# Moving two more experts of the mixture layer from the DMA scatter path to the one-hot matmul path

A Trainium2 kernel in raw Bass, reviewed for correctness before it was run.

## The reference

~~~python
import numpy as np
import jax
import jax.numpy as jnp
def _softmax(x, axis=-1):
    return jax.nn.softmax(x, axis=axis)
def _gelu(x):
    return jax.nn.gelu(x, approximate=True)
def _silu(x):
    return jax.nn.silu(x)
def _sigmoid(x):
    return jax.nn.sigmoid(x)
def _layernorm(x, axis=-1, eps=1e-05):
    m = jnp.mean(x, axis=axis, keepdims=True)
    v = jnp.var(x, axis=axis, keepdims=True)
    return (x - m) / jnp.sqrt(v + eps)
def _scatter_add(tgt, idx, src, axis=0):
    return tgt.at[idx].add(src)
def _segment_sum(src, seg, n):
    return jax.ops.segment_sum(src, seg, n)
kernel_name = 'mk_macaron_d2_jaxref_r8_dedac5'
def setup_inputs(seed: int=0):
    np.random.seed(seed)
    _w = jnp.asarray
    def _L0_attn_setup():
        import jax, jax.numpy as jnp
        import numpy as np
        B, S, D = (2, 256, 128)
        NH, KVH = (16, 4)
        HD = D // NH
        ROPE_BASE = 10000.0
        def rotate_half(x):
            half = x.shape[-1] // 2
            x1, x2 = (x[..., :half], x[..., half:])
            return jnp.concatenate((-x2, x1), axis=-1)
        def rope_cache(seq_len, head_dim, base, dtype):
            half = head_dim // 2
            inv_freq = 1.0 / base ** (jnp.arange(half, dtype=jnp.float32) / max(1, half))
            t = jnp.arange(seq_len, dtype=jnp.float32)
            freqs = jnp.einsum('i,j->ij', t, inv_freq)
            emb = jnp.concatenate((freqs, freqs), axis=-1)
            cos = jnp.cos(emb)[None, None].astype(dtype)
            sin = jnp.sin(emb)[None, None].astype(dtype)
            return (sin, cos)
        key = jax.random.key(seed)
        ks = jax.random.split(key, 5)
        s = 0.02
        return {'x': jax.random.normal(ks[0], (B, S, D), dtype=jnp.float32), 'Wq': jax.random.normal(ks[1], (D, D), dtype=jnp.float32) * s, 'Wk': jax.random.normal(ks[2], (D, KVH * HD), dtype=jnp.float32) * s, 'Wv': jax.random.normal(ks[3], (D, KVH * HD), dtype=jnp.float32) * s, 'Wo': jax.random.normal(ks[4], (D, D), dtype=jnp.float32) * s}
    _L0_attn_in = _L0_attn_setup()
    def _L0_ffn_setup():
        import jax, jax.numpy as jnp
        import numpy as np
        D_MODEL = 128
        M = 64
        INNER = 16
        key = jax.random.key(seed)
        ks = jax.random.split(key, 9)
        def init(k, shape, fan_in):
            bound = 1.0 / np.sqrt(fan_in)
            return jax.random.uniform(k, shape, jnp.float32, -bound, bound)
        x = jax.random.normal(ks[0], (16, 512, D_MODEL), dtype=jnp.float32)
        Win = init(ks[1], (D_MODEL, M), D_MODEL)
        bin_ = init(ks[2], (M,), D_MODEL)
        W1 = init(ks[3], (M, INNER), 1)
        b1 = init(ks[4], (M, INNER), 1)
        W2 = init(ks[5], (M, INNER), INNER)
        b2 = init(ks[6], (M,), INNER)
        Wout = init(ks[7], (M, D_MODEL), M)
        bout = init(ks[8], (D_MODEL,), M)
        return {'x': x, 'Win': Win, 'bin_': bin_, 'W1': W1, 'b1': b1, 'W2': W2, 'b2': b2, 'Wout': Wout, 'bout': bout}
    _L0_ffn_in = _L0_ffn_setup()
    def _L1_attn_setup():
        import jax, jax.numpy as jnp
        import numpy as np
        B, T, D, P, ALPHA, PR = (4, 512, 128, 64, 4, 64)
        key = jax.random.key(seed)
        ks = jax.random.split(key, 9)
        g = lambda k, shape, scale: jax.random.normal(k, shape, jnp.float32) * scale
        return {'x': jax.random.normal(ks[0], (B, T, D), jnp.float32), 'W_toP': g(ks[1], (D, P), D ** (-0.5)), 'W_U': g(ks[2], (D, P, ALPHA), D ** (-0.5)), 'W_F': g(ks[3], (D, P), D ** (-0.5)), 'W_V': g(ks[4], (P, ALPHA), 1.0), 'W_lam': g(ks[5], (P, PR), P ** (-0.5)), 'B_mat': g(ks[6], (P, PR), P ** (-0.5)), 'C_mat': g(ks[7], (PR, P), PR ** (-0.5)), 'W_fromP': g(ks[8], (P, D), P ** (-0.5))}
    _L1_attn_in = _L1_attn_setup()
    def _L1_ffn_setup():
        import jax, jax.numpy as jnp
        import numpy as np
        NUM_EXPERTS = 8
        EXPERT_CAPACITY = 2.0
        DIM = 128
        HIDDEN_DIM = 512
        key = jax.random.key(seed)
        k_x, k_g, k_w1, k_w2 = jax.random.split(key, 4)
        n, t, d, f, e = (8, 128, DIM, HIDDEN_DIM, NUM_EXPERTS)
        x = jax.random.normal(k_x, (n, t, d), dtype=jnp.float32)
        gate_w = jax.random.normal(k_g, (e, d), dtype=jnp.float32) * 0.02
        w1 = jax.random.normal(k_w1, (e, d, f), dtype=jnp.float32) * 0.02
        w2 = jax.random.normal(k_w2, (e, f, d), dtype=jnp.float32) * 0.02
        return {'x': x, 'gate_w': gate_w, 'w1': w1, 'w2': w2}
    _L1_ffn_in = _L1_ffn_setup()
    _d = {'L0_attn_x': _L0_attn_in['x'], 'L0_attn_Wq': _L0_attn_in['Wq'], 'L0_attn_Wk': _L0_attn_in['Wk'], 'L0_attn_Wv': _L0_attn_in['Wv'], 'L0_attn_Wo': _L0_attn_in['Wo'], 'L0_ffn_Win': _L0_ffn_in['Win'], 'L0_ffn_bin_': _L0_ffn_in['bin_'], 'L0_ffn_W1': _L0_ffn_in['W1'], 'L0_ffn_b1': _L0_ffn_in['b1'], 'L0_ffn_W2': _L0_ffn_in['W2'], 'L0_ffn_b2': _L0_ffn_in['b2'], 'L0_ffn_Wout': _L0_ffn_in['Wout'], 'L0_ffn_bout': _L0_ffn_in['bout'], 'L1_attn_W_toP': _L1_attn_in['W_toP'], 'L1_attn_W_U': _L1_attn_in['W_U'], 'L1_attn_W_F': _L1_attn_in['W_F'], 'L1_attn_W_V': _L1_attn_in['W_V'], 'L1_attn_W_lam': _L1_attn_in['W_lam'], 'L1_attn_B_mat': _L1_attn_in['B_mat'], 'L1_attn_C_mat': _L1_attn_in['C_mat'], 'L1_attn_W_fromP': _L1_attn_in['W_fromP'], 'L1_ffn_gate_w': _L1_ffn_in['gate_w'], 'L1_ffn_w1': _L1_ffn_in['w1'], 'L1_ffn_w2': _L1_ffn_in['w2']}
    _x0 = _d['L0_attn_x']
    _d['L0_attn_x'] = jax.random.normal(jax.random.fold_in(jax.random.key(seed), 1), (16, 512, 128), dtype=_x0.dtype)
    del _x0
    return _d
def reference(L0_attn_x, L0_attn_Wq, L0_attn_Wk, L0_attn_Wv, L0_attn_Wo, L0_ffn_Win, L0_ffn_bin_, L0_ffn_W1, L0_ffn_b1, L0_ffn_W2, L0_ffn_b2, L0_ffn_Wout, L0_ffn_bout, L1_attn_W_toP, L1_attn_W_U, L1_attn_W_F, L1_attn_W_V, L1_attn_W_lam, L1_attn_B_mat, L1_attn_C_mat, L1_attn_W_fromP, L1_ffn_gate_w, L1_ffn_w1, L1_ffn_w2):
    def _L0_attn_ref(x, Wq, Wk, Wv, Wo):
        import jax, jax.numpy as jnp
        import numpy as np
        B, S, D = (2, 256, 128)
        NH, KVH = (16, 4)
        HD = D // NH
        ROPE_BASE = 10000.0
        def rotate_half(x):
            half = x.shape[-1] // 2
            x1, x2 = (x[..., :half], x[..., half:])
            return jnp.concatenate((-x2, x1), axis=-1)
        def rope_cache(seq_len, head_dim, base, dtype):
            half = head_dim // 2
            inv_freq = 1.0 / base ** (jnp.arange(half, dtype=jnp.float32) / max(1, half))
            t = jnp.arange(seq_len, dtype=jnp.float32)
            freqs = jnp.einsum('i,j->ij', t, inv_freq)
            emb = jnp.concatenate((freqs, freqs), axis=-1)
            cos = jnp.cos(emb)[None, None].astype(dtype)
            sin = jnp.sin(emb)[None, None].astype(dtype)
            return (sin, cos)
        bsz, seq_len, _ = x.shape
        scale = HD ** (-0.5)
        q = (x @ Wq).reshape(bsz, seq_len, NH, HD).transpose(0, 2, 1, 3)
        k = (x @ Wk).reshape(bsz, seq_len, KVH, HD).transpose(0, 2, 1, 3)
        v = (x @ Wv).reshape(bsz, seq_len, KVH, HD).transpose(0, 2, 1, 3)
        sin, cos = rope_cache(seq_len, HD, ROPE_BASE, q.dtype)
        q = q * cos + rotate_half(q) * sin
        k = k * cos + rotate_half(k) * sin
        rep = NH // KVH
        k = jnp.repeat(k, rep, axis=1)
        v = jnp.repeat(v, rep, axis=1)
        att = jnp.einsum('bhqd,bhkd->bhqk', q, k) * scale
        causal = jnp.tril(jnp.ones((seq_len, seq_len), dtype=bool))
        att = jnp.where(causal, att, jnp.finfo(att.dtype).min)
        att = jax.nn.softmax(att, axis=-1)
        y = jnp.einsum('bhqk,bhkd->bhqd', att, v)
        y = y.transpose(0, 2, 1, 3).reshape(bsz, seq_len, NH * HD)
        return y @ Wo
    def _L0_ffn_ref(x, Win, bin_, W1, b1, W2, b2, Wout, bout):
        import jax, jax.numpy as jnp
        import numpy as np
        D_MODEL = 128
        M = 64
        INNER = 16
        s = jnp.einsum('btd,dm->btm', x, Win) + bin_
        h = jax.nn.relu(s[..., None] * W1 + b1)
        g = jnp.einsum('btmh,mh->btm', h, W2) + b2
        out = jnp.einsum('btm,md->btd', g, Wout) + bout
        return out
    def _L1_attn_ref(x, W_toP, W_U, W_F, W_V, W_lam, B_mat, C_mat, W_fromP):
        import jax, jax.numpy as jnp
        import numpy as np
        B, T, D, P, ALPHA, PR = (4, 512, 128, 64, 4, 64)
        pre = jnp.einsum('btd,dp->btp', x, W_toP)
        U = jnp.einsum('btd,dpa->btpa', x, W_U)
        Fg = jax.nn.sigmoid(jnp.einsum('btd,dp->btp', x, W_F))
        Y = U * W_V
        t = Y.sum(-1) + pre
        lam = jax.nn.sigmoid(jnp.einsum('btp,pr->btr', Fg, W_lam))
        u_in = jnp.einsum('btp,pr->btr', t, B_mat)
        def step(s, inp):
            l, u = inp
            s = l * s + u
            return (s, s)
        s0 = jnp.zeros((x.shape[0], PR), x.dtype)
        _, s_seq = jax.lax.scan(step, s0, (lam.transpose(1, 0, 2), u_in.transpose(1, 0, 2)))
        s_seq = s_seq.transpose(1, 0, 2)
        t_tilde = t + jnp.einsum('btr,rp->btp', s_seq, C_mat)
        h = jnp.einsum('btp,pd->btd', t_tilde, W_fromP)
        return h
    def _L1_ffn_ref(x, gate_w, w1, w2):
        import jax, jax.numpy as jnp
        import numpy as np
        NUM_EXPERTS = 8
        EXPERT_CAPACITY = 2.0
        DIM = 128
        HIDDEN_DIM = 512
        n, t, d = x.shape
        e = gate_w.shape[0]
        k = int(EXPERT_CAPACITY * t / e)
        scores = jnp.einsum('ntd,ed->nte', x, gate_w)
        probs = jax.nn.softmax(scores, axis=-1)
        g, m = jax.lax.top_k(probs.transpose(0, 2, 1), k)
        batch_idx = jnp.arange(n)[:, None, None]
        xin = x[batch_idx, m]
        h = jnp.einsum('nekd,edf->nekf', xin, w1)
        h = jax.nn.gelu(h, approximate=False)
        h = jnp.einsum('nekf,efd->nekd', h, w2)
        out_tok = g[..., None] * h
        out = jnp.zeros((n, t, d), dtype=x.dtype).at[batch_idx, m].add(out_tok)
        return out
    x = L0_attn_x
    x = x + 0.5 * _L0_ffn_ref(_layernorm(x, axis=-1), L0_ffn_Win, L0_ffn_bin_, L0_ffn_W1, L0_ffn_b1, L0_ffn_W2, L0_ffn_b2, L0_ffn_Wout, L0_ffn_bout)
    x = x + _L0_attn_ref(_layernorm(x, axis=-1), L0_attn_Wq, L0_attn_Wk, L0_attn_Wv, L0_attn_Wo)
    x = x + 0.5 * _L0_ffn_ref(_layernorm(x, axis=-1), L0_ffn_Win, L0_ffn_bin_, L0_ffn_W1, L0_ffn_b1, L0_ffn_W2, L0_ffn_b2, L0_ffn_Wout, L0_ffn_bout)
    x = x + 0.5 * _L1_ffn_ref(_layernorm(x, axis=-1), L1_ffn_gate_w, L1_ffn_w1, L1_ffn_w2)
    x = x + _L1_attn_ref(_layernorm(x, axis=-1), L1_attn_W_toP, L1_attn_W_U, L1_attn_W_F, L1_attn_W_V, L1_attn_W_lam, L1_attn_B_mat, L1_attn_C_mat, L1_attn_W_fromP)
    x = x + 0.5 * _L1_ffn_ref(_layernorm(x, axis=-1), L1_ffn_gate_w, L1_ffn_w1, L1_ffn_w2)
    return x
_drawn_inputs = setup_inputs
def setup_inputs(seed=0):
    import zlib
    import numpy as np
    out = dict(_drawn_inputs(seed))
    spreads = {}
    factors = {'L0_attn_Wq': 8.0,
     'L0_attn_Wk': 8.0,
     'L0_attn_Wv': 5.475,
     'L0_attn_Wo': 5.554,
     'L0_ffn_bin_': 6.747,
     'L1_ffn_gate_w': 8.0,
     'L1_ffn_w1': 8.0,
     'L1_ffn_w2': 8.0}
    for name, (base, spread) in spreads.items():
        noise = np.random.default_rng([zlib.crc32(name.encode()), seed]).standard_normal(out[name].shape)
        drawn = base * np.exp(spread * noise) if base else spread * noise
        out[name] = jnp.asarray(drawn.astype(out[name].dtype))
    for name, factor in factors.items():
        out[name] = (out[name] * factor).astype(out[name].dtype)
    return out
~~~

## The kernel before

This version passed the check below.

Parts that the change does not touch are left out, as marked.

~~~python
from contextlib import ExitStack
import concourse.bass as bass
from concourse import mybir
F32 = mybir.dt.float32
BF16 = mybir.dt.bfloat16
U32 = mybir.dt.uint32
F32R = mybir.dt.float32r
ALU = mybir.AluOpType
ACT = mybir.ActivationFunctionType
AX = mybir.AxisListType
P = 128
NB = 16
T = 512
D = 128
C = T // P
EPS = 1e-5
NH, NKV = 16, 4
HD = D // NH
GH = NH // NKV
SCALE = HD ** -0.5
PARTS = 3
KEPT = [PARTS - j for j in range(PARTS)]
KFIRST = [sum(KEPT[:j]) for j in range(PARTS)]
KQ = sum(KEPT) * HD
KM = KQ + 2
HALF = P // 2
MASKED = -1.0e38
M = 64
INNER = 16
HT = M * INNER // P
HV = {"qkv": 5, "gate": 4}
E = 8
F = 512
FC = F // P
K = 2 * T // E
PR = 64
W = 2
TURNS = NB // W
PACK = [("ident", P), ("win2", P), ("bin2", 1), ("w1p", HT), ("b1p", HT), ("w2p", HT), ("b2p", 1), ("wout2", D), ("pairsum", P),
        ("mhalf", W * C), ("wu", M * 4), ("wtop", M), ("maskf", P), ("self", 2 * P), ("gw", E), ("rowbase", 1),
        ("wq", D), ("wqs", D), ("wk", NKV * HD), ("wks", NKV * HD), ("wv", NKV * HD), ("wo", D)]
PACK_LATE = [("cosq", T), ("sinq", T), ("iota", T)]
# ... lines 43 to 252 left out
def mlp_layer(nc, sem, h, xres, tail_kind, name, x_in=None, constants=None, loads=None, v_all=None,
# ... lines 254 to 257 left out
    with ExitStack() as tmp:
        t = lambda n, s, d: tmp.enter_context(nc.sbuf_tensor(f"{name}_{n}", s, d))
        s = lambda n: sem(f"{name}_{n}")
        bank = lambda n: tmp.enter_context(nc.psum_tensor(f"{name}_{n}_ps", [P, T], F32))
# ... lines 262 to 280 left out
        if qkv:
            KR = NKV * HD
            TILES = [(f"q{b}", P) for b in range(W)] + [("k", W * KR)]
            NT = len(TILES)
            OUT = [16] * W + [16 * W * PARTS]
# ... lines 286 to 294 left out
            EARLY, LATE = range(NT), range(NT, NT + 2)
# ... lines 296 to 632 left out
LA = 3
X_TILES = [[(0, j, 0)] for j in range(GH)] + [[(1, j, 0), (3, j, 384)] for j in range(GH)] + \
          [[(2, i, 0), (2, i + 2, 256)] for i in range(GH // 2)]
NX = len(X_TILES)
S_TILES = [(3, (0, 1)), (3, (2, 3)), (2, (0, 1)), (2, (2, 3)), (1, (0, 1, 2, 3)), (0, (0, 1, 2, 3))]
NS = len(S_TILES)
S_AFTER = {0: 0, 2: 1, 3: 2, 5: 3, 6: 4, 8: 5}
NG = NKV // 2
DEN = 2 * HD
WEIGH = {1: (0,), 4: (1,), 7: (2, 3)}
ROWS_AT, OUTPUT_AT, MISC_AT, PARTS_AT = 4, 7, 9, 7
def attention(nc, sem, h, xres, loads, v_all, next_norm):
    m_dram = nc.dram_tensor("row_max", [2, 2, NH * C, P], BF16, kind="Internal").ap()
    with ExitStack() as tmp:
        t = lambda n, s, d: tmp.enter_context(nc.sbuf_tensor(f"at_{n}", s, d))
        ps = lambda n, s, d: tmp.enter_context(nc.psum_tensor(f"at_{n}_ps", s, d))
# ... lines 649 to 685 left out
        FIRST, LAST = (0, 0, 0), (NB - 1, 1, NB // 2 - 1)
# ... lines 687 to 775 left out
                    for c in range(C):
                        mm = pe.matmul(misc[:, c * P:(c + 1) * P], o_nt[:, c * P:(c + 1) * P], h["wo"][:], start=True, stop=True)
                    mm.then_inc(misc_full, 1)
                def step(n, u, r):
                    for g in range(NKV):
                        ahead, ahead_rows = later(n, u, r, g, LA), later(n, u, r, g, LA - 1)
                        for i in range(NX):
                            less_max(n, u, r, g, i)
                            if ahead is not None and i in S_AFTER:
                                scores(*ahead, S_AFTER[i], (i + 1) % 2)
                            if i == ROWS_AT and ahead_rows is not None:
                                max_rows(*ahead_rows, use(n, g, True))
                            if i in WEIGH and g:
                                weigh(n, u, g - 1, WEIGH[i])
                            elif i in WEIGH and not is_first(n):
                                weigh(n - 1, 1 - u, NKV - 1, WEIGH[i])
                            if i == MISC_AT and g == 3:
                                turn_output(n, 0, use(n, g, False))
                            elif i == MISC_AT and not is_first(n):
                                if g == 0:
                                    turn_output(n - 1, 1, use(n, g, False))
                                elif g == 1:
                                    turn_normal(use(n, g, False))
                                else:
                                    project(use(n, g, False))
                def first():
                    for g in range(LA):
                        for k in range(NS):
                            scores(*FIRST, g, k, 0)
                        if g:
                            max_rows(*FIRST, g - 1, g - 1)
                def flush():
                    n, u, r = LAST
                    done = use(n, NKV - 1, False) + 1
                    for chunks in WEIGH.values():
                        weigh(n, u, NKV - 1, chunks)
                    turn_output(n, 1, done)
                    turn_normal(done + 1)
                    project(done + 2)
                first()
                for n in range(NB):
                    step(n, n % 2, n // 2)
                flush()
            @block.scalar
            def _(act):
                a = nc.scalar
                def copy_rows(n, g, at):
                    act.wait_ge(misc_full, at + 1)
                    after(act, m2_done, n * NKV + g - 1)
                    a.activation(m_row[g % 2][:], misc[0:GH * C, 0:P], ACT.Copy).then_inc(misc_read, 1)
                def copy_output(n, p):
                    act.wait_ge(pv_done, n * NKV + (p + 1) * 2)
                    a.activation(o_t[p][:], o_ps[:], ACT.Copy).then_inc(o_copied, 1)
                def copy_normal(at):
                    act.wait_ge(misc_full, at + 1)
                    a.activation(o_nt[:], misc[:], ACT.Copy).then_inc(misc_read, 1)
                def step(n, u, r):
                    for g in range(NKV):
                        ahead_rows = later(n, u, r, g, LA - 1)
                        after(act, pv_done, n * NKV + g - 1)
                        for i in range(NX):
                            act.wait_ge(x_full, (n * NKV + g) * NX + i + 1)
                            a.activation(p_sb[g % 2][:, i, :], x_ps[i % 2][:], ACT.Exp, scale=SCALE).then_inc(x_read, 1)
                            if i == 0 and g == 2 and not is_first(n):
                                copy_normal(use(n, 1, False))
                            if i == ROWS_AT and ahead_rows is not None:
                                copy_rows(ahead_rows[0], ahead_rows[3], use(n, g, True))
                            if i == OUTPUT_AT and g == 0 and not is_first(n):
                                copy_output(n - 1, 1)
                            elif i == OUTPUT_AT and g == 2:
                                copy_output(n, 0)
                def first():
                    for g in range(LA - 1):
                        copy_rows(0, g, g)
                def flush():
                    done = use(LAST[0], NKV - 1, False) + 1
                    copy_output(LAST[0], 1)
                    copy_normal(done + 1)
                schedule(act, first, step, flush)
            @block.gpsimd
            def _(pool):
                gp = nc.gpsimd
                def values(n, u, before):
                    after(pool, pv_done, before * NKV)
                    pool.sem_inc(pool_turn, 1)
                    of_heads = v_all[:, n, :].rearrange("p (c g d) -> p c g d", c=C, g=NKV)
                    for x in range(2):
                        copy = gp.tensor_copy(va[u][:, :, x::2, x * HD:(x + 1) * HD], of_heads[:, :, x::2, :])
                    copy.then_inc(va_done, 1)
                def max_parts(n, g, at):
                    pool.wait_ge(misc_read, at + 1)
                    if not (isinstance(n, int) and n == 0 and g < 2):
                        pool.wait_ge(m_stored, (n * NKV + g - 1) * 16)
                    pool.sem_inc(pool_turn, 1)
                    gp.tensor_copy(m_parts[g % 2][:, 0, :], m_row[g % 2][:]).then_inc(m1_done, 1)
                    pool.wait_ge(m1_done, n * NKV + g + 1)
                    pool.sem_inc(pool_turn, 1)
                    gp.tensor_tensor(m_parts[g % 2][:, 1, :], m_row[g % 2][:], m_parts[g % 2][:, 0, :], ALU.subtract).then_inc(m2_done, 1)
                def step(n, u, r):
                    for g in range(NKV):
                        ahead_rows = later(n, u, r, g, LA - 1)
                        for i in range(1, NX, 2):
                            pool.wait_ge(x_read, (n * NKV + g) * NX + i + 1)
                            pool.sem_inc(pool_turn, 1)
                            blocks = p_sb[g % 2][:, i - 1:i + 1, :].rearrange("p i (b q) -> p (i b) q", q=P)
                            for part in [blocks[:, 0:8:4]] if i < 4 else [blocks[:, 0:8:4], blocks[:, 3:8:4]] if i < 8 else [blocks[:, 0:8:2]]:
                                sel = gp.affine_select(out=part, in_=part, compare_op=ALU.is_ge, fill=0.0, base=0,
                                                       pattern=[[0, n] for n in part.shape[1:-1]] + [[1, P]], channel_multiplier=-1)
                            sel.then_inc(p_masked, 1)
                            if i == PARTS_AT and ahead_rows is not None:
                                max_parts(ahead_rows[0], ahead_rows[3], use(n, g, True))
                            if i == 7 and g == 1 and not (isinstance(n, int) and n + 1 >= NB):
                                values(n + 1, 1 - u, n)
                def first():
                    for u in range(2):
                        zeros = gp.memset(va[u][:], 0.0)
                    zeros.then_inc(ones_done, 1)
                    pool.wait_ge(ones_done, 1)
                    for u in range(2):
                        for x in range(2):
                            ones = gp.memset(va[u][:, :, x::2, DEN + x], 1.0)
                    ones.then_inc(ones_done, 1)
                    pool.wait_ge(ones_done, 2)
                    values(0, 0, 0)
                    for g in range(LA - 1):
                        max_parts(0, g, g)
                schedule(pool, first, step, lambda: next_norm.root(pool, 0))
            @block.vector
            def _(dve):
                v = nc.vector
                def maxima(n, u, r, g, k):
                    c, heads = S_TILES[k]
                    w, h0 = (c + 1) * P, g * GH + heads[0]
                    dve.wait_ge(s_full, (n * NKV + g) * NS + k + 1)
                    scored = s_ps[k % 2][:].rearrange("p (s x) -> p s x", s=2)[:, :, 0:len(heads) // 2 * w]
                    if len(heads) == 2:
                        out = negmax[u][:, h0:h0 + 2, c]
                    else:
                        scored = scored.rearrange("p s (a w) -> p a s w", w=w)
                        out = negmax[u][:, h0:h0 + GH, c].rearrange("p (a s) -> p a s", s=2)
                    v.tensor_reduce(out, scored, AX.X, ALU.max, negate=True).then_inc(s_read, 1)
                def normalise(n, p, at):
                    dve.wait_ge(misc_full, at + 1)
                    o = misc[:].rearrange("p (c j e) -> p c j e", c=C, e=32)
                    v.reciprocal(rden[:], o[:, :, :, DEN:DEN + 2]).then_inc(o_rden, 1)
                    dve.wait_ge(o_rden, n * NG + p + 1)
                    for x in range(2):
                        first = (2 * p + x) * GH * HD
                        norm = v.tensor_tensor(o_n[:, :, first:first + GH * HD].rearrange("p c (j d) -> p c j d", d=HD),
                                               o[:, :, :, x * HD:(x + 1) * HD],
                                               rden[:, :, :, x].unsqueeze(3).to_broadcast([P, C, GH, HD]), ALU.mult)
                    norm.then_inc(misc_read, 1)
                def add_output(n, at):
                    dve.wait_ge(misc_full, at + 1)
                    v.tensor_tensor(xres[:, n, :], misc[:], xres[:, n, :], ALU.add).then_inc(misc_read, 1)
                def step(n, u, r):
                    for g in range(NKV):
                        ahead = later(n, u, r, g, LA)
                        if ahead is not None:
                            for k in range(NS):
                                maxima(*ahead, k)
                        if g == 3:
                            normalise(n, 0, use(n, g, False))
                        elif g == 0 and not is_first(n):
                            normalise(n - 1, 1, use(n, g, False))
                        elif g == 2 and not is_first(n):
                            add_output(n - 1, use(n, g, False))
                def first():
                    for g in range(LA):
                        for k in range(NS):
                            maxima(*FIRST, g, k)
                def flush():
                    done = use(LAST[0], NKV - 1, False) + 1
                    moments(dve, next_norm, 0)
                    normalise(LAST[0], 1, done)
                    next_norm.apply_dve(dve, 0, None)
                    add_output(LAST[0], done + 2)
                schedule(dve, first, step, flush)
def split_weights(nc, block, sb, sem, h, weights, keep_rows):
    raw = [sb(f"raw{j}", [P, E, F], F32) for j in range(len(weights))]
    loaded = [[sem(f"raw{j}{e}_in") for e in range(E)] for j in range(len(weights))]
    hi_done, lo_done = sem("w_hi_done"), sem("w_lo_done")
    tiles = [(raw[j][:, e], h[f"w{j + 1}_hi"][:, e], h[f"w{j + 1}_lo"][:, e], w[:, e], loaded[j][e])
             for j, w in enumerate(weights) for e in range(E)]
    @block.sync
    def _(sp):
        for x, hi, lo, w, into in tiles:
            sp.dma_start(x, w).then_inc(into, 16)
        keep_rows(sp)
    @block.scalar
    def _(act):
        for x, hi, lo, w, into in tiles:
            act.wait_ge(into, 16)
            nc.scalar.activation(hi, x, ACT.Copy).then_inc(hi_done, 1)
    @block.gpsimd
    def _(pool):
        for n, (x, hi, lo, w, into) in enumerate(tiles):
            pool.wait_ge(hi_done, n + 1)
            nc.gpsimd.tensor_tensor(lo, x, hi.bitcast(F32), ALU.subtract).then_inc(lo_done, 1)
        pool.wait_ge(lo_done, len(tiles))
BY_DMA = (0, 2, 4, 6)
BY_PE = tuple(k for k in range(E) if k not in BY_DMA)
def choose_tokens(nc, sb, sem, h, probs, name, keep_rows, weights=None):
    local = sb(f"{name}_local", [K, NB * E], F32)
    rows = sb(f"{name}_rows", [K, NB * E], U32)
    weight = sb(f"{name}_weight", [K, NB * E], F32)
    with ExitStack() as tmp:
        t = lambda n, s, d: tmp.enter_context(nc.sbuf_tensor(f"{name}_{n}", s, d))
        left = t("left", [P, T], F32)
        vals = t("vals", [P, K], F32)
        found = t("found", [P, K], U32)
        foundf = t("foundf", [P, K], F32)
        foundg = t("foundg", [P, K], F32)
        pps = tmp.enter_context(nc.psum_tensor(f"{name}_pps", [P, T], F32))
        tps = [tmp.enter_context(nc.psum_tensor(f"{name}_tps{j}", [P, P], F32)) for j in range(3)]
        turned, copied, top, indexed, removed, numbers, tables = (
            sem(f"{name}_{n}") for n in ("turned", "copied", "top", "indexed", "removed", "numbers", "tables"))
        with nc.Block() as block:
            if weights is not None:
                split_weights(nc, block, t, sem, h, weights, keep_rows)
            else:
                @block.sync
                def _(sp):
                    keep_rows(sp)
            @block.tensor
            def _(pe):
                for c in range(C):
                    tr = pe.transpose(pps[:, c * P:(c + 1) * P], probs[:, c, :], h["ident"][:])
                tr.then_inc(turned, 1)
                pe.wait_ge(numbers, 2)
                for j, src in enumerate((foundf, foundg, vals)):
                    tr = pe.transpose(tps[j][:], src[:], h["ident"][:])
                tr.then_inc(turned, 1)
            @block.vector
            def _(dve):
                v = nc.vector
                dve.wait_ge(turned, 1)
                v.tensor_copy(left[:], pps[:]).then_inc(copied, 1)
                dve.wait_ge(copied, 1)
                for r in range(K // 8):
                    eight = slice(r * 8, r * 8 + 8)
                    if r:
                        dve.wait_ge(removed, r)
                    v.max(vals[:, eight], left[:]).then_inc(top, 1)
                    dve.wait_ge(top, r + 1)
                    v.max_index(found[:, eight], vals[:, eight], left[:]).then_inc(indexed, 1)
                    v.match_replace(left[:], vals[:, eight], left[:], -1.0).then_inc(removed, 1)
                dve.wait_ge(indexed, K // 8)
                v.tensor_copy(foundf[:], found[:]).then_inc(numbers, 1)
                dve.wait_ge(numbers, 1)
                v.tensor_scalar(foundg[:], foundf[:], h["rowbase"][:], None, ALU.add).then_inc(numbers, 1)
                dve.wait_ge(turned, 2)
                v.tensor_copy(local[:], tps[0][:]).then_inc(tables, 1)
                v.tensor_copy(rows[:], tps[1][:]).then_inc(tables, 1)
                v.tensor_scalar(weight[:], tps[2][:], 0.5, None, ALU.mult).then_inc(tables, 1)
                dve.wait_ge(tables, 3)
    return local, rows, weight
def experts_layer(nc, sem, h, xres, xn_dram, sum_dram, probs, name, out, weights=None, next_norm=None):
    U = 2
    S = E
    TU = NB // U
    HC = FC // 2
    N = U * K
    with ExitStack() as tmp:
        t = lambda n, s, d: tmp.enter_context(nc.sbuf_tensor(f"{name}_{n}", s, d))
        ps = lambda n, s: tmp.enter_context(nc.psum_tensor(f"{name}_{n}_ps", s, F32))
        s = lambda n: sem(f"{name}_{n}")
        two = lambda n, sh, d=F32R: [t(f"{n}{j}", sh, d) for j in range(2)]
        sums_set = s("sums_set")
        of_batch = lambda n: sum_dram[n % U][n * T:(n + 1) * T, :].rearrange("(c p) d -> p c d", p=P)
        in_chunks = lambda n: xres[:, n, :].rearrange("p (c d) -> p c d", c=C)
        def keep_rows(sp):
            for n in range(NB):
                sp.dma_start(of_batch(n), in_chunks(n)).then_inc(sums_set, 16)
        local, rows, weight = choose_tokens(nc, lambda n, sh, d: tmp.enter_context(nc.sbuf_tensor(n, sh, d)), sem, h, probs, name,
                                            keep_rows, weights)
        loc_c, wgt_c = two("loc_c", [K, U], F32), two("wgt_c", [K, U], F32)
        x_in = [[t(f"x_in{k}{u}", [K, D], F32) for u in range(U)] for k in range(S)]
        x_hi, x_lo = two("x_hi", [D, N]), two("x_lo", [D, N])
        hid = two("hid", [P, HC, N], F32)
        hid_hi, hid_lo = two("hid_hi", [P, FC, N]), two("hid_lo", [P, FC, N])
        y_t = two("y_t", [D, N], F32)
        y_hi, y_lo = two("y_hi", [K, U, D]), two("y_lo", [K, U, D])
        y_row = {k: t(f"y_row{k}", [K, U, D], F32) for k in BY_DMA}
        hot = two("hot", [K, U, T])
        acc_sb = [t(f"acc_sb{u}", [D, T], F32) for u in range(U)]
        t_ps, yt_ps, y_ps, o_ps = ps("t", [D, N]), ps("yt", [D, N]), ps("y", [K, U, D]), ps("o", [P, T])
        h_ps = [ps(f"h{j}", [P, HC, N]) for j in range(2)]
        acc = [ps(f"acc{u}", [D, T]) for u in range(U)]
        gathered = [[s(f"gathered{k}{u}") for u in range(U)] for k in range(S)]
        scattered = {k: [s(f"scattered{k}{u}") for u in range(U)] for k in BY_DMA}
        reloaded = [s(f"reloaded{u}") for u in range(U)]
        cols_done, hot_done = s("cols_done"), s("hot_done")
        t_full, xh_done, xl_done, h_full, gelu_done, hl_done = (
            s("t_full"), s("xh_done"), s("xl_done"), s("h_full"), s("gelu_done"), s("hl_done"))
        yt_full, yt_read, y_full, yh_done, yl_done, returned = (
            s("yt_full"), s("yt_read"), s("y_full"), s("yh_done"), s("yl_done"), s("returned"))
        acc_read, o_full, x_added, stored = s("acc_read"), s("o_full"), s("x_added"), s("stored")
        whole = lambda a: a.bitcast(F32)
        def slots(eng, slot, between=None):
            for k in range(S):
                slot(0, k)
            with eng.Fori(0, TU - 1) as r:
                for k in range(S):
                    slot(r + 1, k)
            for k in range(S - 1):
                slot(TU, k)
                if between is not None:
                    between(k)
        def step_at(i, k, stage):
            if k < stage:
                i, k = i - 1, k + S
            k -= stage
            if isinstance(i, int) and not 0 <= i < TU:
                return None
            return i, k, i * S + k
        def run(i, k, *stages):
            for stage, work in stages:
                at = step_at(i, k, stage)
                if at is not None:
                    work(*at)
        SUMS_AT = S + 3
        TURN_AT = [SUMS_AT + 2 + u for u in range(U)]
        def turn_at(i, k, slot):
            if slot - S != k or (isinstance(i, int) and i == 0):
                return None
            return i - 1
        with nc.Block() as block:
            @block.gpsimd
            def _(pool):
                def gather(i, k):
                    after(pool, t_full, (i - 1) * S + k + 1)
                    for u in range(U):
                        at = (i * U + u) * E + k
                        nc.gpsimd.indirect_dma_start(
                            out=x_in[k][u][:], out_offset=None, in_=xn_dram,
                            in_offset=bass.IndirectOffsetOnAxis(ap=rows[:, at:at + 1], axis=0)).then_inc(gathered[k][u], 16)
                def scatter(i, k):
                    pool.wait_ge(yl_done, i * S + k + 1)
                    if (i, k) == (0, BY_DMA[0]):
                        pool.wait_ge(sums_set, NB * 16)
                    for u in range(U):
                        if k != BY_DMA[0]:
                            pool.wait_ge(scattered[BY_DMA[BY_DMA.index(k) - 1]][u], i * 16 + 16)
                        at = (i * U + u) * E + k
                        nc.gpsimd.indirect_dma_start(
                            out=sum_dram[u], out_offset=bass.IndirectOffsetOnAxis(ap=rows[:, at:at + 1], axis=0),
                            in_=y_row[k][:, u, :], in_offset=None, compute_op=ALU.add).then_inc(scattered[k][u], 16)
                LAG = 4
                for k in range(S):
                    gather(0, k)
                for q in range(TU * S + LAG):
                    if q + S < TU * S:
                        gather(q // S + 1, q % S)
                    if q >= LAG and (q - LAG) % S in BY_DMA:
                        scatter((q - LAG) // S, (q - LAG) % S)
                if next_norm is not None:
                    next_norm.root(pool, 0)
            @block.tensor
            def _(pe):
                def transpose(i, k, q):
                    after(pe, xl_done, q)
                    for u in range(U):
                        pe.wait_ge(gathered[k][u], i * 16 + 16)
                        mm = pe.transpose(t_ps[:, u * K:(u + 1) * K], x_in[k][u][:], h["ident"][:])
                    mm.then_inc(t_full, 1)
                def up(i, k, q):
                    pe.wait_ge(xl_done, q + 1)
                    pairs = [(h["w1_hi"], x_hi), (h["w1_hi"], x_lo), (h["w1_lo"], x_hi)]
                    for half in range(2):
                        after(pe, gelu_done, (q - 1) * 2 + half + 1)
                        for f in range(HC):
                            at = (half * HC + f) * P
                            for j, (w1, x) in enumerate(pairs):
                                mm = pe.matmul(h_ps[half][:, f, :], w1[:, k, at:at + P], x[k % 2][:], start=(j == 0), stop=(j == len(pairs) - 1))
                        mm.then_inc(h_full, 1)
                def down(i, k, q):
                    after(pe, yt_read, q)
                    pairs = [(h["w2_hi"], hid_hi), (h["w2_hi"], hid_lo), (h["w2_lo"], hid_hi)]
                    for f in range(FC):
                        if f % HC == 0:
                            pe.wait_ge(hl_done, q * 2 + f // HC + 1)
                        for j, (w2, x) in enumerate(pairs):
                            mm = pe.matmul(yt_ps[:], w2[:, k, f * D:(f + 1) * D], x[k % 2][:, f, :], start=(f == 0 and j == 0),
                                           stop=(f == FC - 1 and j == len(pairs) - 1))
                    mm.then_inc(yt_full, 1)
                def transpose_back(i, k, q):
                    pe.wait_ge(yt_read, q + 1)
                    after(pe, yl_done, q)
                    for u in range(U):
                        mm = pe.transpose(y_ps[:, u, :], y_t[k % 2][:, u * K:(u + 1) * K], h["ident"][:])
                    mm.then_inc(y_full, 1)
                def give_back(i, k, q):
                    if k in BY_DMA:
                        return
                    pe.wait_ge(yl_done, q + 1)
                    pe.wait_ge(hot_done, i * len(BY_PE) + BY_PE.index(k) + 1)
                    if k == BY_PE[0]:
                        after(pe, acc_read, i * U)
                    for u in range(U):
                        pe.matmul(acc[u][:], y_hi[k % 2][:, u, :], hot[k % 2][:, u, :], start=(k == BY_PE[0]), stop=False, skip_group_check=True)
# ... lines 1177 to 1189 left out
            def _(act):
# ... lines 1191 to 1203 left out
                def weigh(i, k, q):
                    if k in BY_DMA:
                        return
                    act.wait_ge(y_full, q + 1)
# ... lines 1208 to 1220 left out
            def _(dve):
# ... lines 1222 to 1235 left out
                def weigh(i, k, q):
                    if k in BY_DMA:
                        dve.wait_ge(y_full, q + 1)
                        dve.wait_ge(cols_done, q * 2 + 2)
# ... lines 1240 to 1249 left out
                def one_hot(i, k, q):
                    if k in BY_DMA:
                        return
                    dve.wait_ge(cols_done, q * 2 + 1)
# ... lines 1254 to 1272 left out
            def _(sp):
                for n in range(NB):
                    sp.wait_ge(scattered[BY_DMA[-1]][n % U], n // U * 16 + 16)
                    sp.dma_start(in_chunks(n), of_batch(n)).then_inc(reloaded[n % U], 16)
                    if out is not None and n % U == U - 1:
# ... lines 1278 to 1282 left out
def scan_layer(nc, sem, h, xres, xn_dram, probs, norm1):
    with ExitStack() as tmp:
        t = lambda n, s, d: tmp.enter_context(nc.sbuf_tensor(f"sc_{n}", s, d))
        s = lambda n: sem(f"sc_{n}")
        bank = lambda n: tmp.enter_context(nc.psum_tensor(f"sc_{n}_ps", [P, T], F32))
# ... lines 1288 to 1410 left out
def program(nc, w, out):
    with ExitStack() as ctx:
        sb = lambda n, s, d: ctx.enter_context(nc.sbuf_tensor(n, s, d))
        sem = lambda n: ctx.enter_context(nc.semaphore(n))
        dram = lambda n, s, d: nc.dram_tensor(n, s, d, kind="Internal").ap()
# ... lines 1416 to 1425 left out
        def layer(build, *args, **kw):
            sems = []
            def sem(n):
                sems.append(nc.alloc_semaphore(name=n))
# ... lines 1430 to 1434 left out
        with ExitStack() as both:
            loads = Loads(lambda n, s, d: both.enter_context(nc.sbuf_tensor(n, s, d)), sem, q_dram, k_dram)
# ... lines 1437 to 1444 left out
_OUTS = [((16, 512, 128), 'float32')]
def layouts(i):
# ... lines 1447 to 1475 left out
    w["cosk"], w["sink"] = (np.tile(np.repeat(x, NKV, 0), (W, 1)) for x in (cos, sin))
    at = np.arange(P)
    w["ident"] = np.eye(P, dtype=f32)
    w["pairsum"] = np.tile(np.eye(M, dtype=f32), (2, 2))
# ... lines 1480 to 1492 left out
def kernel(**inputs):
# ... lines 1494 to 1499 left out
    for name, a in layouts(inputs).items():
        arrays[f"in_{name}_dram"] = a
        w[name] = nc.dram_tensor(f"in_{name}_dram", a.shape, _mybir.dt.from_np(a.dtype), kind="ExternalInput").ap()
    outs = [nc.dram_tensor(f"out_{i}_dram", s, _mybir.dt.from_np(_np.dtype(d)), kind="ExternalOutput").ap()
# ... lines 1504 to 1508 left out
~~~

## The change

The expert layer returns each expert's weighted rows in one of two ways. Either an accumulating indirect DMA adds them into `sum_dram`, or a matmul against a one-hot matrix adds them into the PSUM banks `acc[u]`. The change leaves only experts 0 and 2 on the DMA path and gives 1, 3, 4, 5, 6 and 7 to TensorE. The serial chain of scatters per pair of batches halves, and the `xres` reload can start sooner; counts and flags follow from `BY_DMA` and `BY_PE`.

~~~diff
--- before.py
+++ after.py
@@ -972,9 +972,9 @@
         for n, (x, hi, lo, w, into) in enumerate(tiles):
             pool.wait_ge(hi_done, n + 1)
             nc.gpsimd.tensor_tensor(lo, x, hi.bitcast(F32), ALU.subtract).then_inc(lo_done, 1)
         pool.wait_ge(lo_done, len(tiles))
-BY_DMA = (0, 2, 4, 6)
+BY_DMA = (0, 2)
 BY_PE = tuple(k for k in range(E) if k not in BY_DMA)
 def choose_tokens(nc, sb, sem, h, probs, name, keep_rows, weights=None):
     local = sb(f"{name}_local", [K, NB * E], F32)
     rows = sb(f"{name}_rows", [K, NB * E], U32)
~~~

## The check

The check is the build for the chip, then a run in the instruction-level simulator with its race detector on. The run must end, and the outputs must be finite and agree with the reference within bounds. The ways it can end:

A. it passes
B. a data race: two accesses to the same memory (SBUF, PSUM or DRAM) that nothing orders, a PSUM bank conflict among them
C. a semaphore race: a wait that different increments can meet, or an increment or clear that is not ordered with a wait and can change what the wait sees
D. deadlock or hang: instructions wait on each other for ever, whether the build finds the cycle, the simulator stops, or the run times out
E. NaN or inf turns up in an output or on the way
F. wrong values: finite, but they differ from the reference by more than the check allows
G. a read of memory that was never written or still holds another tile's data, or an access out of bounds
H. the build refuses the kernel: no space, an operand or instruction that the hardware rules do not allow, or a check of the builder such as low-precision accumulation
I. the chip stops the program with an error

## The review, before the run

The change moves one tuple, so every place that depended on which experts were listed, or on which came last, needs checking.

**Flags and counts.** `BY_PE` becomes (1, 3, 4, 5, 6, 7). Its first and last members stay 1 and 7, so `start=(k == BY_PE[0])` and the `acc_read` guard fall where they did. `hot_done` is awaited as `i * len(BY_PE) + BY_PE.index(k) + 1`, which follows the tuple. `yl_done` counts all eight experts. Safe as far as shown.

**`hot`, `y_hi`, `y_lo`, indexed `k % 2`.** Before, only slot 1 was used, by experts two apart. Now the slots run 1, 1, 0, 1, 0, 1, and successive uses of one slot are still at least two experts apart. A guard that held before still protects the data. If a hidden guard waits for every earlier `returned`, experts 4, 5, 6 and 7 now wait on their direct neighbour. That deadlocks only if `one_hot` runs a stage earlier than it appears to.

**Space.** `y_row` shrinks from four tiles to two. The eight PSUM banks are unchanged.

**Scatter chain.** Expert 2 waits for `scattered[0][u]`, and the first scatter waits for `sums_set`. SP waits for `scattered[BY_DMA[-1]]`, now expert 2, which implies expert 0. The sums are complete when read. Reuse of `y_row[2]` should be guarded as for the old members.

**`reloaded[u]`: least trust.** SP issues `sp.dma_start(in_chunks(n), of_batch(n)).then_inc(reloaded[n % U], 16)`, so batches 1 and 3 share `reloaded[1]`. VectorE's add for batch 1 needs 16 on it. That is sound only if reload 1 has landed before reload 3 is issued. The Trainium skill's DMA page warns that two DMAs in flight on one semaphore can jointly reach a threshold before the first has landed.

SP itself never waits on `reloaded` in the lines shown. The protection must come round through VectorE's add, Pool's next scatter and SP's wait on that scatter. The natural stages are transpose 0, up 1, down 2, transpose back and weigh 3, give back 4. They agree with `SUMS_AT = S + 3`, since expert 7 is given back at slot 7 + 4 = 11. `TURN_AT` is then slots 13 and 14 for u = 0 and 1; there VectorE should wait for `reloaded[u]` and add pair 0.

- Old last scatter of pair 1: expert 6, q = 14, weighed at slot 17. Both adds precede it, so reloads 0 and 1 had landed before reloads 2 and 3.
- New last scatter of pair 1: expert 2, q = 10, weighed at slot 13. The u = 1 add comes at slot 14, after `yl_done` reaches 11. The u = 0 add shares slot 13.

Other edges do not close the gap. Before scatter 10, Pool runs gather(2, 6), which waits for `t_full` 15, the transpose at slot 14. That transpose needs `xl_done` 14, produced at VectorE slot 13. At most it may cover the u = 0 add through reuse of `o_ps`. It does not cover the wait on `reloaded[1]`. The scatter of expert 0 was weighed earlier still.

Nothing shown therefore puts reload 1's completion before reload 3's issue. The wait for 16 on `reloaded[1]` can be met by increments of either. The `out is not None` branch may order this in the final layer, but the first expert layer, which should have no `out`, lacks it. In practice reload 1 starts about eight slots earlier, so values would probably be right; the race detector should object. The mixed wait should surface before a plain data race on `xres`.

**Numerics.** Two more experts use the hi/lo split and one-hot matmuls already in use. No concern.

The remaining doubt is the hidden stage list and where VectorE waits for `reloaded`.

A 0.21, B 0.12, C 0.50, D 0.11, E 0.01, F 0.02, G 0.01, H 0.01, I 0.01

Forecast: C.

## The result

The version failed with a semaphore race.

~~~text
SemaphoreRace: SP (I-15899) increments semaphore 192:e1_reloaded0 from 16 to 32 and is not ordered after DVE (I-19981)'s wait for it >= 16, which can be met by SP (I-15895) (incremented it to 16) and also by this update: on hardware the wait may pass after either.
~~~

## The repair

A later version passed the same check. Against the failing version:

~~~diff
--- before.py
+++ after.py
@@ -1266,18 +1266,20 @@
                 def first_norm(k):
                     if k == 1:
                         moments(dve, next_norm, 0)
                     elif k == 3:
                         next_norm.apply_dve(dve, 0, None)
                 slots(dve, slot, first_norm if next_norm is not None else None)
             @block.sync
             def _(sp):
                 for n in range(NB):
+                    if n >= U:
+                        sp.wait_ge(x_added, n - U + 1)
                     sp.wait_ge(scattered[BY_DMA[-1]][n % U], n // U * 16 + 16)
                     sp.dma_start(in_chunks(n), of_batch(n)).then_inc(reloaded[n % U], 16)
                     if out is not None and n % U == U - 1:
                         for m in range(n - U + 1, n + 1):
                             sp.wait_ge(x_added, m + 1)
                             sp.dma_start(out[m].rearrange("(c p) d -> p c d", p=P), in_chunks(m)).then_inc(stored, 16)
                 if out is not None:
                     sp.wait_ge(stored, 16 * NB)
 def scan_layer(nc, sem, h, xres, xn_dram, probs, norm1):
~~~

## Why

The two lines that matter stand in the SP loop of `experts_layer`:

`sp.wait_ge(scattered[BY_DMA[-1]][n % U], n // U * 16 + 16)`
`sp.dma_start(in_chunks(n), of_batch(n)).then_inc(reloaded[n % U], 16)`

With U = 2, batches 0 and 2 raise the same semaphore, `reloaded[0]`. The message names the step from 16 to 32, so the offending update is the second on that semaphore: the reload of batch 2. The update to 16 is the reload of batch 0. VectorE's wait for at least 16 is meant for batch 0.

Where `out` is None, nothing in this loop directly makes SP wait until VectorE has taken batch 0's count. There SP waits only for a scatter. Any order between VectorE's wait and the reload of batch 2 therefore has to come indirectly, through the work that the scatter itself waits for. The tuple sets how much work that is.

For batch 2 the scatter is the one of pair 1 by `BY_DMA[-1]`, for u = 0, and the wait value is 2 // 2 * 16 + 16 = 32.

- Before the change the expert is 6. `pool.wait_ge(yl_done, i * S + k + 1)` asks for 8 + 6 + 1 = 15. With LAG = 4 Pool issues this scatter at q = 18, after gather(3, 2), which asks `t_full` for 19.
- After the change the expert is 2. The `yl_done` wait is 8 + 2 + 1 = 11. The scatter comes at q = 14, after gather(2, 6), which asks `t_full` for 15.

Both requirements fall by four experts. The version before passed, so its longer chain led back past VectorE's wait. In the failing version no path remains, and the checker finds that either reload can meet the wait.

The layer in the message, `e1`, has no help from the output branch. With `out` given, SP would wait for `x_added` 1 and 2 at n = 1, before it issued the reload of batch 2. The race thus implies that `out` is None there, provided `x_added` rises after VectorE's wait, as the repair assumes.

The repair is two lines:

`if n >= U:`
`sp.wait_ge(x_added, n - U + 1)`

The existing `sp.wait_ge(x_added, m + 1)` shows the convention: count m + 1 means that batch m has been added. At n = 2 SP now waits for 1, batch 0's add; at n = 3 it waits for 2, batch 1's add. In general batch n - 2 must be finished before its semaphore rises again. VectorE's wait lies before that add, so only the intended increment can meet it.

This is a real order, not a silenced report. It does not close a cycle for batch 2, since batch 0's reload was issued two trips earlier, and the repaired version passed. In a layer with `out` the wait is redundant, because SP has already waited that far. The repair has no other lines, and `BY_DMA` stays (0, 2).

The evidence does not settle where in its slot VectorE waits on `reloaded`, nor which edge carried the old order. The message reports one pair; whether `reloaded[1]` raced as well is not shown, though the repair covers both parities.

## On a chip

It could do harm: the Trainium skill's DMA page says that the engines of one DMA finish independently, so two DMAs in flight on one semaphore can together reach a threshold before the first has landed. VectorE could then take batch 0's rows in `xres` before the scattered sums had arrived. By the code, reload 0 waits for pair 0's scatter and reload 2 for pair 1's, so the window looks narrow; no chip run is shown.

## The review in hindsight

The forecast was right. The step that decided it was "SP itself never waits on `reloaded` in the lines shown", followed by a check of whether the order came round through the scatter. The review also saw that a layer without `out` loses the `x_added` waits.

It did not name the parity that the tool reported. It worked the case out for `reloaded[1]`, batches 1 and 3, and allowed of the gather's edge that "At most it may cover the u = 0 add". The tool reported `e1_reloaded0`, batches 0 and 2, so no such cover existed. The slot positions rested on a stage list that the review named as hidden and part of its remaining doubt. The printed waits alone already showed, for both parities, that the chain shortens by four experts: `yl_done` falls from 15 to 11 and `t_full` from 19 to 15 before the scatter that SP waits for. Whether that loses the order depends on lines left out.

## What to carry to other kernels

When several DMAs in turn raise one semaphore, look for the line that stops the issuer until the consumer has taken the previous count. If the order only comes round through other engines, a change to which item is last in a chain can remove it while every count still agrees. Compute the wait values on that chain before and after the change, and test the path in each call of the layer, since an optional branch may supply it in one and not in another. An explicit wait on the consumer's own progress semaphore, placed before the next issue, can replace such an indirect order; check that this semaphore rises after the consumer's wait, that the awaited value names the item last issued on the shared semaphore, and that the new wait closes no cycle.
